# A change to a kernel

A Trainium2 kernel in raw Bass. Each change is traced through the code before it is run; then its result is given, and at the end why.

## The inputs

From the reference program:

~~~python
kernel_name = 'mk_xattn_ffn_d2_seqx_r4_4dfbb6'
~~~

The reference program's inputs, by name, type and shape:

~~~text
x: float32 [4, 512, 512]
ctx_2048: float32 [4, 512, 512]
L0_xattn_Wi: float32 [1536, 16]
L0_xattn_bi: float32 [16]
L0_xattn_Wf: float32 [1536, 16]
L0_xattn_bf: float32 [16]
L0_xattn_ln_scale: float32 [512]
L0_ffn_router_w: float32 [16, 512]
L0_ffn_e_bias: float32 [16]
L0_ffn_gate_up_proj: float32 [16, 384, 512]
L0_ffn_down_proj: float32 [16, 512, 192]
L0_ffn_shared_gate_w: float32 [192, 512]
L0_ffn_shared_up_w: float32 [192, 512]
L0_ffn_shared_down_w: float32 [512, 192]
L1_ffn_w_gate: float32 [2048, 512]
L1_ffn_w_up: float32 [2048, 512]
L1_ffn_w_down: float32 [512, 2048]
~~~

## The kernel

This version passes the check below. Parts that the changes do not touch are left out, as marked.

~~~python
from contextlib import ExitStack, contextmanager
from itertools import chain
import concourse.bass as bass
from concourse import mybir
F32 = mybir.dt.float32
F32R = mybir.dt.float32r
BF16 = mybir.dt.bfloat16
I32 = mybir.dt.int32
U32 = mybir.dt.uint32
ALU = mybir.AluOpType
ACT = mybir.ActivationFunctionType
AX = mybir.AxisListType
P = 128
B, S, E = 4, 512, 512
NT = B * S // P
CPB = S // P
KC = E // P
NH, DH = 16, 32
HPG = P // DH
NG = NH // HPG
V1 = DH + 1
QSCALE = float(DH) ** -0.5
EPS_LN, EPS_H = 1e-5, 1e-6
NEG = -1e30
NE, TOPK, FI = 16, 4, 192
FH = FI // 2
MT = 256
SHARED_T = B * S // MT
ROUTED_T = (TOPK * B * S + NE * (MT - 1)) // MT
ETILES = SHARED_T + ROUTED_T
HALVES = 2 * ETILES
SHARED_ROWS = SHARED_T * MT
ROWS = ETILES * MT
ZROWS = (ROWS - SHARED_ROWS) // NT
ZP = ZROWS // 8
assert ZP * 8 * NT == ROWS - SHARED_ROWS and ZP <= P
HID = 2048
BLK = 256
NBLK = HID // BLK
HCB = BLK // P
XSCALE = float(S) ** -0.5
QK = 6
X_STEPS = 18
MLSTM_STEPS = 11
class Steps:
    def __init__(self, eng, sem):
        self.eng, self.sem, self.base, self.n = eng, sem, 0, 0
    def __call__(self, ins):
        ins.then_inc(self.sem, 1)
        self.n += 1
        self.eng.wait_ge(self.sem, self.base + self.n)
    def tell(self, ins):
        ins.then_inc(self.sem, 1)
        self.n += 1
    def before(self, k):
        self.eng.wait_ge(self.sem, self.base + self.n - k)
    @contextmanager
    def loop(self, trips, per):
        start = self.base + self.n
        with self.eng.Fori(0, trips) as i:
            self.base, self.n = start + i * per, 0
            yield i
            assert self.n == per, (self.n, per)
        self.base, self.n = start + trips * per, 0
def done(n, credit=2):
    return n + 1 + credit
class Arena:
    def __init__(self, nc, at):
        self.nc, self.at = nc, at
    def __call__(self, name, shape, dt=F32):
        size = {BF16: 2}.get(dt, 4)
        for n in shape[1:]:
            size *= n
        t = self.nc.alloc_sbuf_tensor_at(name, shape, dt, offset=self.at)
        self.at += (size + 31) // 32 * 32
        assert self.at <= self.nc.sbuf_usable_end, (name, self.at)
        return t
def build(nc, x, ctx, ctxT, Wi, bi, Wf, bf, ln_scale, router_wT, e_bias, gate_upT, downT,
          w_gateT, w_upT, w_downT, out, stop=99):
    with ExitStack() as stack:
        def sem(name):
            return stack.enter_context(nc.semaphore(name))
        base = (nc.sbuf_base + 63) // 64 * 64
        keep = Arena(nc, base)
        X = keep("X", [P, NT, E])
        ident = keep("ident", [P, P])
        stats = keep("stats", [P, NT, 6])
        mv = keep("mv", [P, NT, 2])
        std = keep("std", [P, NT])
        rstd = keep("rstd", [P, NT])
        statsx = keep("statsx", [P, CPB, 6])
        mvx = keep("mvx", [P, CPB, 2])
        stdx = keep("stdx", [P, CPB])
        rstdx = keep("rstdx", [P, CPB])
        eps = keep("eps", [P, 2])
        slot = keep("slot", [P, NT, TOPK], U32)
        ck = keep("ck", [P, NT, TOPK])
        etab = keep("etab", [1, ETILES + 1], I32)
        pA, pB, pC, pD = [stack.enter_context(nc.psum_tensor(f"p{n}", [P, 2, 512], F32)) for n in "ABCD"]
        M_dram = nc.dram_tensor("M_dram", (P, S), F32, kind="Internal").ap()
        Xs = nc.dram_tensor("Xs", (ROWS, E), F32, kind="Internal").ap()
        Ys = nc.dram_tensor("Ys", (ROWS, E), F32, kind="Internal").ap()
        a1 = Arena(nc, keep.at)
        qT = a1("qT", [P, NT, KC, P])
# ... lines 105 to 116 left out
        IG = a1a("IG", [P, S])
        FG = a1a("FG", [P, S])
# ... lines 119 to 124 left out
        WQ = a1a("WQ", [P, S])
        WK = a1a("WK", [P, S])
        NR = a1a("NR", [P, S])
# ... lines 128 to 130 left out
        DG = a1a("DG", [P, CPB, P])
        a1b = Arena(nc, a1.at)
# ... lines 133 to 137 left out
        qs = a1b("qs", [P, 2, KC, P])
        qe = a1b("qe", [P, 2, NG, HPG, P])
        Dm = a1b("Dm", [P, 2, NH, P])
        Cm = a1b("Cm", [P, 2, NH, P])
        St = a1b("St", [P, NH, V1])
        stm = a1b("stm", [P, NH, V1])
        h1 = a1b("h1", [P, NH, V1])
        sq = a1b("sq", [P, NH, DH])
        hsum = a1b("hsum", [P, NH])
        den = a1b("den", [P, NT, NH])
        vsum = a1b("vsum", [P, NT, NH])
        rec = a1b("rec", [P, NT, NH])
        gain = a1b("gain", [P, NT, NH])
        a2 = Arena(nc, keep.at)
        xn2 = a2("xn2", [P, NT, E])
        xT2 = a2("xT2", [P, 2, KC, P])
        rw = a2("rw", [P, KC, NE])
        eb = a2("eb", [P, NE])
        sc = a2("sc", [P, NT, NE])
        sw = a2("sw", [P, NT, NE])
        eq = a2("eq", [P, NT, NE])
        oh = a2("oh", [P, TOPK, NT, NE])
# ... lines 160 to 201 left out
        G = a4("G", [P, CPB, TOPK + 1, E])
# ... lines 203 to 234 left out
        mv_ready, std_ready, qn_ready = sem("mv_ready"), sem("std_ready"), sem("qn_ready")
# ... lines 236 to 243 left out
        qs_ready, v1_ready, D_ready, sq_ready, hl_ready, std_h_ready = [sem(n) for n in ("qs_ready", "v1_ready", "D_ready", "sq_ready", "hl_ready", "std_h_ready")]
        qe_ready, kw_ready, arg_masked, St_ready, St_decayed = [sem(n) for n in ("qe_ready", "kw_ready", "arg_masked", "St_ready", "St_decayed")]
        xn2_ready, rout_loaded = sem("xn2_ready"), sem("rout_loaded")
        sc_done, sc_ready, sel_ready, pos_done = sem("sc_done"), sem("sc_ready"), sem("sel_ready"), sem("pos_done")
# ... lines 248 to 258 left out
        k_hi_x, k_lo_x, v_hi_x, v_lo_x = [sem(n) for n in ("k_hi_x", "k_lo_x", "v_hi_x", "v_lo_x")]
        mvx_ready, stdx_ready, qf_ready, q_hi_x, q_lo_x = [sem(n) for n in ("mvx_ready", "stdx_ready", "qf_ready", "q_hi_x", "q_lo_x")]
        s_done, s_sig, s_hi_x, s_lo_x, o_done, o_added = [sem(n) for n in ("s_done", "s_sig", "s_hi_x", "s_lo_x", "o_done", "o_added")]
        xn4_ready, fT_done, f_hi_ready, f_lo_ready = [sem(n) for n in ("xn4_ready", "fT_done", "f_hi_ready", "f_lo_ready")]
        fw_loaded = [sem(f"fw_loaded{p}") for p in range(2)]
        fw_hi, fw_lo = sem("fw_hi"), sem("fw_lo")
        fgu, fsg_ready, fh_ready, fh_hi_ready, fh_lo_ready, fdn, fadd, next_stats = [
            sem(n) for n in ("fgu", "fsg_ready", "fh_ready", "fh_hi_ready", "fh_lo_ready", "fdn", "fadd", "next_stats")]
        out_written = sem("out_written")
        mixed = sem("mixed")
        ENGINES = 5
        def stage_end(eng, k):
            eng.drain().then_inc(stage_done[k], 1)
            eng.wait_ge(stage_done[k], ENGINES)
        def bc(ap, shape):
            while len(ap.shape) < len(shape):
                ap = ap.unsqueeze(len(ap.shape))
            return ap.to_broadcast(shape)
        def flat(ap):
            return ap.rearrange("p a b -> p (a b)")
        def heads(ap):
            return ap.rearrange("p (h d) -> p h d", h=NH)
        def heads_of(t):
            return qT[:, bass.ds(t, 1)].rearrange("p o k n -> p (o k n)").rearrange("p (h d) -> p h d", h=NH)
        def mlstm_tiles(loop):
            with loop(B - 1) as i:
                for k in range(1, CPB + 1):
                    yield i, k, True
            for k in range(1, CPB):
                yield B - 1, k, False
        def where(i, k):
            return CPB * i + k, i + k // CPB, k % CPB, k % 2, 48 * (2 * i + k // 2 + 1)
        E_LOOPS = (HALVES - 2) // 4 - 1
        S_LOOPS = 2 * SHARED_T // 4 - 1
        KEPT = 2 * S_LOOPS - 1
        def shared_steps(eng):
            with eng.Fori(0, S_LOOPS) as i:
                for k in range(1, 5):
                    yield i, k, True
        def routed_steps(eng):
            with eng.Fori(S_LOOPS, E_LOOPS) as i:
                for k in range(1, 5):
                    yield i, k, True
            for k in range(1, HALVES - 4 * E_LOOPS):
                yield E_LOOPS, k, False
        def both_steps(eng):
            yield from shared_steps(eng)
            yield from routed_steps(eng)
        def weights_loaded(i, m):
            skipped = 0 if isinstance(i, int) and 2 * i + m < 2 else S_LOOPS - m % 2
            return 32 * (i + m // 2 + 1 - skipped)
        def batch_steps(loop):
            with loop(B - 1) as b:
                yield b, True
            yield B - 1, False
        UNITS = NBLK * B
        F_LOOPS = (UNITS - B) // 8
        def ffn_first():
            for k in range(1, B):
                yield 0, k, True
        def ffn_steps(eng):
            with eng.Fori(0, F_LOOPS) as i:
                for k in range(B, B + 8):
                    yield i, k, True
            for k in range(B, UNITS - 8 * F_LOOPS):
                yield F_LOOPS, k, False
        def tbank(i):
            return (pC, pD)[i // 2][:, i % 2]
        block = stack.enter_context(nc.Block())
        @block.sync
        def _(sp):
            def store_X():
                for b in range(B):
                    sp.dma_start(out[b].rearrange("(i p) f -> p i f", p=P), X[:, CPB * b:CPB * (b + 1), :]).then_inc(out_written, 16)
                sp.wait_ge(out_written, 16 * B)
# ... lines 334 to 356 left out
                    zrow = sp.snap(t * ZROWS + SHARED_ROWS)
                    sp.wait_ge(qk_done, done(NG * (t - 2) + 3, QK))
                    sp.dma_start(kT[:, p], ctxT[bass.ds(b, 1), :, c * P:(c + 1) * P].rearrange("o (k p) s -> p (o k) s", p=P)).then_inc(tile_loaded[p], 16)
                    sp.dma_start(cx[:, p], ctx[bass.ds(b, 1), c * P:(c + 1) * P, :].rearrange("o p f -> p (o f)")).then_inc(tile_loaded[p], 16)
                    sp.dma_start(Mb[:, p], M_dram[bass.ds(b * 32, NH), c * P:(c + 1) * P].unsqueeze(0).to_broadcast([P, NH, P])).then_inc(tile_loaded[p], 16)
                    sp.dma_start(Xs[bass.ds(zrow, ZROWS), :].rearrange("(r p) f -> p r f", p=ZP),
                                 zero[0:ZP, :].unsqueeze(1).to_broadcast([ZP, 8, E])).then_inc(zero_filled, 16)
            sp.wait_ge(zero_filled, 16 * NT)
            stage_end(sp, 1)
            if stop <= 1:
                store_X()
                return
            sp.dma_start(rw[:, :, :], router_wT.rearrange("(k p) e -> p k e", p=P)).then_inc(rout_loaded, 16)
            sp.dma_start(eb[:, :], e_bias.rearrange("(o f) -> o f", o=1).to_broadcast([P, NE])).then_inc(rout_loaded, 16)
            def load_rows(i, m):
                p, n = m % 2, 2 * i + m
                if not isinstance(i, int):
                    n = sp.snap(n)
                row, turned = n * MT, done(2 * n - 3, 3)
                sp.wait_ge(xT_e, turned)
                sp.sem_inc(sp_note, 1)
                sp.dma_start(xr[:, p], Xs[bass.ds(row, MT), :].rearrange("(q p) f -> p q f", p=P)).then_inc(xr_loaded[p], 16)
            def load_weights(i, m, e=None):
                p, n = m % 2, 2 * i + m
                if not isinstance(i, int):
                    n = sp.snap(n)
                for s in (gw_hi, gw_lo, dw_hi, dw_lo):
                    sp.wait_ge(s, done(n - 2))
                sp.sem_inc(sp_note, 1)
                if e is None:
                    e = sp.value_load(etab[0:1, bass.ds(n, 1)], min_val=0, max_val=NE)
                sp.dma_start(gu_raw[:, p], gate_upT[bass.ds(e, 1)].rearrange("o p k f -> p (o k) f")).then_inc(ew_loaded[p], 16)
                sp.dma_start(dn_raw[:, p], downT[bass.ds(e, 1)].rearrange("o p j f -> p (o j) f")).then_inc(ew_loaded[p], 16)
            def store_half(i, k):
                u, q = 4 * i + k, k % 2
                sp.wait_ge(y_e, done(u))
                sp.dma_start(Ys[bass.ds(u * P, P), :], yo[:, q]).then_inc(ys_written[q], 16)
            load_weights(0, 0, e=0)
            load_weights(0, 1, e=0)
            sp.wait_ge(xn2_ready, NT)
            sp.dma_start(Xs[0:SHARED_ROWS, :].rearrange("(t p) f -> p t f", p=P), xn2[:, :, :]).then_inc(shared_stored, 16)
            sp.wait_ge(shared_stored, 16)
            for m in range(3):
# ... lines 400 to 424 left out
            def load_k(b):
                sp.dma_start(cr[:, 0], ctx[bass.ds(b, 1)].rearrange("o (i p) f -> p (o i) f", p=P)).then_inc(k_loaded, 16)
            def load_v(b):
                sp.dma_start(cr[:, 1], ctxT[bass.ds(b, 1)].rearrange("o (k p) s -> p (o k) s", p=P)).then_inc(v_loaded, 16)
            def load_shared(b, i):
                sp.dma_start(G[:, i, TOPK, :], Ys[bass.ds((CPB * b + i) * P, P), :]).then_inc(gs_loaded[i], 16)
# ... lines 431 to 442 left out
            def load_block(i, p):
                blk = 2 * i + p
                sp.wait_ge(fw_hi, done(blk - 2))
                sp.wait_ge(fw_lo, done(blk - 2))
                for m, w in enumerate((w_gateT, w_upT, w_downT)):
                    sp.dma_start(w_raw[p][:, m], w[bass.ds(blk, 1)].rearrange("o p f -> p (o f)")).then_inc(fw_loaded[p], 16)
# ... lines 449 to 463 left out
        def _(pool):
# ... lines 465 to 492 left out
            def weighted_k(i, k):
                t, b, c, p, loads = where(i, k)
                if c < CPB - 1:
                    pool.wait_ge(tile_loaded[p], loads)
                    pool.wait_ge(qk_done, done(NG * (t - 2) + 3, QK))
                    pool.tensor_tensor(kw[:, p], heads(cx[:, p]), bc(tk[:, 1, c, bass.ds(b * 32, NH)], [P, NH, DH]),
                                       ALU.mult).then_inc(kw_ready, 1)
            def mask(i, k):
                t, b, c, p, loads = where(i, k)
                pool.wait_ge(arg_ready, done(t))
                pool.sem_inc(pool_note, 1)
                pool.affine_select(out=Dm[:, p], in_=Dm[:, p], compare_op=ALU.is_ge, fill=masked,
                                   base=0, pattern=[[0, NH], [1, P]], channel_multiplier=-1).then_inc(arg_masked, 1)
            def state(i, k):
                t, b, c, p, loads = where(i, k)
                if c < CPB - 1:
                    pool.wait_ge(inter_done, done(3 * b + c - 1))
                    if c > 0:
                        pool.tensor_tensor(St[:, :, :], St[:, :, :], bc(decB[:, c, bass.ds(b * 32, NH)], [P, NH, V1]),
                                           ALU.mult).then_inc(St_decayed, 1)
                        pool.wait_ge(St_decayed, 3 * b + c + 1)
                    pool.wait_ge(stm_ready, done(3 * b + c))
                    if c == 0:
                        pool.sem_inc(St_decayed, 1)
                        pool.tensor_copy(St[:, :, :], stm[:, :, :]).then_inc(St_ready, 1)
                    else:
                        pool.tensor_tensor(St[:, :, :], St[:, :, :], stm[:, :, :], ALU.add).then_inc(St_ready, 1)
            def scaled(i, k):
                t = CPB * i + k
                pool.wait_ge(sq_ready, done(t))
                pool.sem_inc(pool_note, 1)
                hc = heads_of(t)
                pool.tensor_tensor(hc, hc, heads(lnb[:, :]), ALU.mult).then_inc(hl_ready, 1)
            weighted_k(0, 0)
            mask(0, 0)
# ... lines 528 to 530 left out
            for i, k, looped in mlstm_tiles(lambda n: pool.Fori(0, n)):
                more = looped or CPB * i + k + 1 < NT
                if more:
                    weighted_k(i, k + 1)
                    mask(i, k + 1)
                scaled(i, k - 1)
                state(i, k)
            scaled(0, NT - 1)
            stage_end(pool, 1)
            if stop <= 1:
                return
            pool.memset(onesb[:, :], 1.0)
            pool.memset(tri[:, :], 1.0)
            pool.memset(d0[:, :, :], 1.0)
            pool.memset(ton[:, :], 1.0)
            pool.iota(iota256[:, :], [[MT, 8]], base=0, channel_multiplier=0, allow_small_or_imprecise_dtypes=True)
            pool.iota(iotan[:, :], [[1, ETILES + 1]], base=0, channel_multiplier=0, allow_small_or_imprecise_dtypes=True)
            steps(pool.iota(iotam[:, :], [[1, NE]], base=-99, channel_multiplier=0, allow_small_or_imprecise_dtypes=True))
            pool.affine_select(out=tri[:, :], in_=tri[:, :], compare_op=ALU.is_gt, fill=0.0,
                               base=0, pattern=[[1, P]], channel_multiplier=-1)
# ... lines 551 to 553 left out
            def gu_split(i, m):
                p, n = m % 2, 2 * i + m
                pool.wait_ge(gw_hi, done(n))
                pool.tensor_tensor(gu_lo[:, p], gu_raw[:, p], gu_hi[:, p].bitcast(F32), ALU.subtract).then_inc(gw_lo, 1)
            def dn_split(i, m):
                p, n = m % 2, 2 * i + m
                pool.wait_ge(dw_hi, done(n))
                pool.tensor_tensor(dn_lo[:, p], dn_raw[:, p], dn_hi[:, p].bitcast(F32), ALU.subtract).then_inc(dw_lo, 1)
# ... lines 562 to 568 left out
            for t in range(NT):
                for k in range(TOPK):
                    pool.indirect_dma_start(out=Xs, out_offset=bass.IndirectOffsetOnAxis(ap=slot[:, t, k:k + 1], axis=0),
                                            in_=xn2[:, t, :], in_offset=None).then_inc(xs_written, 16)
            gu_split(S_LOOPS, 1)
            for i, k, looped in routed_steps(pool):
# ... lines 575 to 579 left out
            def gather(b, tiles):
                for i in tiles:
                    t = CPB * b + i
                    if b >= 1:
                        pool.wait_ge(g_used, t - CPB + 1)
                    for k in range(TOPK):
                        pool.indirect_dma_start(out=G[:, i, k, :], out_offset=None, in_=Ys,
                                                in_offset=bass.IndirectOffsetOnAxis(ap=slot[:, t, k:k + 1], axis=0)).then_inc(g_loaded[i], 16)
# ... lines 588 to 597 left out
            def w_split(i, m):
                p, blk = m % 2, 2 * i + m
                pool.wait_ge(fw_hi, done(blk))
                pool.tensor_tensor(w_lo[p][:, :, :], w_raw[p][:, :, :], w_hi[p][:, :, :].bitcast(F32), ALU.subtract).then_inc(fw_lo, 1)
# ... lines 602 to 605 left out
            def h_split(i, k):
                for j in range(HCB):
                    pool.wait_ge(fh_hi_ready, done(HCB * (8 * i + k) + j))
                    pool.tensor_tensor(fh_lo[:, k % 2, j], fh[:, j], fh_hi[:, k % 2, j].bitcast(F32), ALU.subtract).then_inc(fh_lo_ready, 1)
# ... lines 610 to 615 left out
        def _(act):
# ... lines 617 to 619 left out
            steps = Steps(act, act_step)
            def std_of(tiles):
                return act.activation(std[:, tiles], mv[:, tiles, 1], ACT.Sqrt, bias=eps[:, 0:1])
            act.wait_ge(consts_ready, 1)
            for b in range(B):
                act.wait_ge(mv_ready, b + 1)
                std_of(slice(CPB * b, CPB * (b + 1))).then_inc(std_ready, 1)
                for k in range(KC):
                    act.wait_ge(xT_done, KC * b + k + 1)
                    act.activation(qT[:, CPB * b:CPB * (b + 1), k], (pA, pB)[k // 2][:, k % 2].rearrange("p (i n) -> p i n", n=P), ACT.Copy).then_inc(xT_kept, 1)
            act.wait_ge(gates_kept, B)
            steps(act.activation(t1[:, :], FG[:, :], ACT.Abs))
# ... lines 632 to 647 left out
            def prepare(i, k):
# ... lines 649 to 657 left out
                act.wait_ge(intra_done, done(t - 2))
                act.activation(v1[:, p, :, 0:DH], heads(cx[:, p]), ACT.Copy).then_inc(v1_ready, 1)
                act.wait_ge(arg_masked, done(t))
                act.activation(Dm[:, p], Dm[:, p], ACT.Exp).then_inc(D_ready, 1)
            def squares(i, k):
                t = CPB * i + k
                act.wait_ge(hc_ready, done(t))
                act.wait_ge(sq_used, done(t - 1))
                act.sem_inc(act_note, 1)
                act.activation(sq[:, :, :], heads_of(t), ACT.Square).then_inc(sq_ready, 1)
            prepare(0, 0)
            prepare(0, 1)
            for i, k, looped in mlstm_tiles(lambda n: act.Fori(0, n)):
                if looped or CPB * i + k + 1 < NT:
                    prepare(i, k + 1)
                squares(i, k - 1)
            squares(0, NT - 1)
            act.wait_ge(var_ready, 1)
            act.activation(flat(gain[:, :, :]), flat(vsum[:, :, :]), ACT.Sqrt).then_inc(std_h_ready, 1)
            stage_end(act, 1)
            if stop <= 1:
                return
            act.wait_ge(mv_ready, B + 1)
            std_of(slice(0, NT)).then_inc(std_ready, 1)
            for t in range(NT):
                act.wait_ge(xT_done, KC * B + t + 1)
                if t >= 2:
                    act.wait_ge(sc_done, t - 1)
                act.activation(flat(xT2[:, t % 2]), pA[:, t % 2], ACT.Copy).then_inc(xT_kept, 1)
            def gu_split(i, m):
                p, n = m % 2, 2 * i + m
                act.wait_ge(ew_loaded[p], weights_loaded(i, m))
                act.wait_ge(gu_e, done(2 * n - 3, 3))
                act.activation(gu_hi[:, p], gu_raw[:, p], ACT.Copy).then_inc(gw_hi, 1)
            def dn_split(i, m):
                p, n = m % 2, 2 * i + m
                act.wait_ge(ew_loaded[p], weights_loaded(i, m))
                act.wait_ge(dn_e, done(2 * n - 3, 3))
                act.activation(dn_hi[:, p], dn_raw[:, p], ACT.Copy).then_inc(dw_hi, 1)
            def x_split(i, k):
                u, q = 4 * i + k, k % 2
                act.wait_ge(xT_e, done(u, 3))
                act.wait_ge(gu_e, done(u - 2, 3))
                act.activation(flat(x_hi[:, q]), pA[:, q], ACT.Copy).then_inc(x_hi_e, 1)
            def silu(i, k):
                u, q = 4 * i + k, k % 2
                act.wait_ge(gu_e, done(u, 3))
                act.wait_ge(hh_e, done(u - 2))
                act.activation(sg[:, q], pB[:, q, 0:FI], ACT.Silu).then_inc(sg_e, 1)
            def h_split(i, k):
                u, q = 4 * i + k, k % 2
                act.wait_ge(hT_e, done(u))
                act.wait_ge(dn_e, done(u - 2, 3))
                act.activation(flat(h_hi[:, q]), pC[0:FH, q, 0:2 * P], ACT.Copy).then_inc(h_hi_e, 1)
            def y_keep(i, k):
                u, q = 4 * i + k, k % 2
                act.wait_ge(dn_e, done(u, 3))
                act.wait_ge(ys_written[q], 16 * (2 * i + k // 2 + 1))
                act.activation(yo[:, q], pD[:, q], ACT.Copy).then_inc(y_e, 1)
            def step(i, k, looped):
                h_split(i, k - 1)
                if looped or 4 * i + k + 1 < HALVES:
                    x_split(i, k + 1)
            def step_end(i, k):
                silu(i, k)
                y_keep(i, k - 1)
            for m in range(2):
                gu_split(0, m)
                dn_split(0, m)
            for s in (gw_hi, dw_hi):
                act.wait_ge(s, done(1))
                act.sem_inc(s, KEPT)
            act.wait_ge(sc_done, NT)
            act.activation(flat(sc[:, :, :]), pC[:, 0, 0:NT * NE], ACT.Sigmoid).then_inc(sc_ready, 1)
            x_split(0, 0)
            x_split(0, 1)
            silu(0, 0)
            for i, k, looped in shared_steps(act):
                step(i, k, looped)
                step_end(i, k)
            gu_split(S_LOOPS, 1)
            for i, k, looped in routed_steps(act):
                step(i, k, looped)
# ... lines 741 to 748 left out
            def k_split(b):
                act.wait_ge(k_loaded, 16 * (b + 1))
                act.activation(k_hi[:, :, :], cr[:, 0], ACT.Copy).then_inc(k_hi_x, 1)
            def v_split(b):
                act.wait_ge(v_loaded, 16 * (b + 1))
                act.activation(v_hi[:, :, :], cr[:, 1], ACT.Copy).then_inc(v_hi_x, 1)
            def q_split(b):
                act.wait_ge(mvx_ready, b + 1)
                act.activation(stdx[:, :], mvx[:, :, 1], ACT.Sqrt, bias=eps[:, 0:1]).then_inc(stdx_ready, 1)
                act.wait_ge(qf_ready, b + 1)
                act.activation(q_hi[:, :, :], qf[:, :, :], ACT.Copy).then_inc(q_hi_x, 1)
# ... lines 760 to 762 left out
            for b, more in batch_steps(lambda n: act.Fori(0, n)):
                for n in range(KC):
                    act.wait_ge(s_done, KC * b + n + 1)
                    act.activation(sf[:, n], pA[:, n % 2], ACT.Sigmoid, scale=XSCALE).then_inc(s_sig, 1)
                    act.wait_ge(s_sig, done(KC * b + n))
                    act.activation(s_hi[:, n], sf[:, n], ACT.Copy).then_inc(s_hi_x, 1)
# ... lines 769 to 773 left out
            def w_split(i, m):
                p, blk = m % 2, 2 * i + m
                act.wait_ge(fw_loaded[p], 48 * (i + m // 2 + 1))
                act.wait_ge(fdn, done(4 * (4 * blk - 5) + 3, 20))
                act.activation(w_hi[p][:, :, :], w_raw[p][:, :, :], ACT.Copy).then_inc(fw_hi, 1)
            w_split(0, 0)
            stage_end(act, 4)
            if stop <= 4:
                return
            act.wait_ge(mv_ready, B + 2)
            std_of(slice(0, NT)).then_inc(std_ready, 1)
            def f_split(g):
                for i in range(CPB):
                    t = CPB * g + i
                    act.wait_ge(fT_done, t + 1)
                    act.activation(f_hi[:, :, t * P:(t + 1) * P], tbank(i).rearrange("p (k n) -> p k n", k=KC), ACT.Copy).then_inc(f_hi_ready, 1)
            def gated(i, k):
                v = 8 * i + k
                for j in range(HCB):
                    act.wait_ge(fgu, done(HCB * v + j))
                    act.wait_ge(fh_ready, done(HCB * v + j - 2))
                    act.activation(fsg[:, j], pA[:, j], ACT.Silu).then_inc(fsg_ready, 1)
                for j in range(HCB):
                    act.wait_ge(fh_ready, done(HCB * v + j))
                    act.wait_ge(fdn, done(4 * (v - 2) + 3, 20))
                    act.activation(fh_hi[:, k % 2, j], fh[:, j], ACT.Copy).then_inc(fh_hi_ready, 1)
# ... lines 800 to 813 left out
        def _(dve):
# ... lines 815 to 818 left out
            def gates_keep(b):
                dve.wait_ge(gates_done, b + 1)
                dve.tensor_scalar(IG[32 * b:32 * b + NH, :], pC[0:NH, b % 2], gb[0:NH, 0:1], None, ALU.add)
                dve.tensor_scalar(FG[32 * b:32 * b + NH, :], pC[32:32 + NH, b % 2], gb[32:32 + NH, 0:1], None, ALU.add).then_inc(gates_kept, 1)
            def f_split(g):
                for i in range(CPB):
                    t = CPB * g + i
                    dve.wait_ge(f_hi_ready, t + 1)
                    ts = slice(t * P, (t + 1) * P)
                    dve.tensor_tensor(f_lo[:, :, ts], tbank(i).rearrange("p (k n) -> p k n", k=KC), f_hi[:, :, ts].bitcast(F32),
                                      ALU.subtract).then_inc(f_lo_ready, 1)
            def stats_of(t):
                steps(dve.bn_stats(stats[:, t, :], X[:, t, :]))
                return dve.bn_aggr(mv[:, t, :], stats[:, t, :])
            def normed(dst, t):
                return dve.tensor_scalar(dst, X[:, t, :], mv[:, t, 0:1], rstd[:, t:t + 1], ALU.subtract, ALU.mult)
            dve.wait_ge(small_loaded, 80)
            dve.tensor_tensor(wg[:, KC:2 * KC, :], wg[:, KC:2 * KC, :], wg[:, 2 * KC:, :], ALU.add).then_inc(wg_ready, 1)
            for b in range(B):
                dve.wait_ge(x_loaded[b], 16)
                for i in range(CPB):
                    ins = stats_of(CPB * b + i)
                ins.then_inc(mv_ready, 1)
                dve.wait_ge(mv_ready, b + 1)
                dve.wait_ge(std_ready, b + 1)
                steps(dve.reciprocal(rstd[:, CPB * b:CPB * (b + 1)], std[:, CPB * b:CPB * (b + 1)]))
                if b >= 2:
# ... lines 846 to 856 left out
            steps(dve.tensor_tensor(Aq[:, :], IG[:, :], Fc[:, :], ALU.subtract))
            dve.tensor_tensor_scan(Mq[:, :], onesf[:, :], Aq[:, :], -3e38, ALU.mult, ALU.max).then_inc(aM_ready, 1)
            dve.wait_ge(aM_ready, 1)
            dve.tensor_tensor(t2[:, :], Fc[:, :], Mq[:, :], ALU.add)
            dve.tensor_copy(mprev[:, 0:1], Mq[:, 0:1])
            dve.tensor_copy(mprev[:, 1:CPB], Mq[:, P - 1:S - P:P])
            dve.tensor_scalar(mneg[:, :], Mq[:, P - 1:S:P], -1.0, None, ALU.mult).then_inc(aM_ready, 1)
            dve.wait_ge(exps_ready, 1)
            for c in range(CPB):
# ... lines 866 to 869 left out
            def exponents(i, k):
                t, b, c, p, loads = where(i, k)
                dve.wait_ge(tile_loaded[p], loads)
                dve.tensor_tensor(Dm[:, p], bc(tk[:, 3, c, bass.ds(b * 32, NH)], [P, NH, P]), Mb[:, p], ALU.subtract).then_inc(arg_ready, 1)
            def weights(i, k, groups):
                t, b, c, p, loads = where(i, k)
                dve.wait_ge(D_ready, done(t))
                dve.wait_ge(intra_done, done(t - 2))
                for j in groups:
                    dve.wait_ge(qk_done, done(NG * t + j, QK))
                    dve.tensor_tensor(Cm[:, p, HPG * j:HPG * (j + 1), :], Dm[:, p, HPG * j:HPG * (j + 1), :],
                                      pA[:, j % 2].rearrange("p (i s) -> p i s", i=HPG), ALU.mult).then_inc(C_ready, 1)
            def state_part(i, k):
                t, b, c, p, loads = where(i, k)
                if c < CPB - 1:
                    dve.wait_ge(st_done, done(3 * b + c))
                    dve.wait_ge(St_ready, done(3 * b + c - 1))
                    dve.tensor_tensor(stm[:, :, :].rearrange("p (j h) e -> p j (h e)", j=2), pD[:, :, 0:8 * V1],
                                      mask264[:, :, :].rearrange("p h e -> p (h e)").unsqueeze(1).to_broadcast([P, 2, 8 * V1]),
                                      ALU.mult).then_inc(stm_ready, 1)
            OUT = pB[:, :, 0:8 * V1].rearrange("p j (h e) -> p j h e", e=V1)
            INT = pC[:, :, 0:8 * V1].rearrange("p j (h e) -> p j h e", e=V1)
            H1 = h1[:, :, :].rearrange("p (j h) e -> p j h e", j=2)
            def gather_heads(i, k):
                t, b, c, p, loads = where(i, k)
                cols = bass.ds(b * 32, NH)
                dve.wait_ge(intra_done, done(t))
                if c == 0:
                    dve.tensor_copy(H1, OUT).then_inc(h1_read, 1)
                else:
                    dve.wait_ge(inter_done, done(3 * b + c - 1))
                    wq = tk[:, 0, c, cols].rearrange("p (j h) -> p j h", j=2).unsqueeze(3).to_broadcast([P, 2, 8, V1])
                    steps(dve.tensor_tensor(H1, INT, wq, ALU.mult))
                    dve.tensor_tensor(H1, H1, OUT, ALU.add).then_inc(h1_read, 1)
            def center(i, k):
                t, b, c, p, loads = where(i, k)
                dve.wait_ge(h1_read, done(t))
                steps(dve.tensor_reduce(hsum[:, :], h1[:, :, 0:DH], AX.X, ALU.add))
                dve.scalar_tensor_tensor(out=heads_of(t), in0=bc(hsum[:, :], [P, NH, DH]), scalar=-1.0 / DH, in1=h1[:, :, 0:DH],
                                         op0=ALU.mult, op1=ALU.add).then_inc(hc_ready, 1)
                steps(dve.tensor_copy(den[:, bass.ds(t, 1), :].rearrange("p o h -> p (o h)"), h1[:, :, DH]))
            def variance(i, k):
                t = CPB * i + k
                dve.wait_ge(sq_ready, done(t))
                dve.tensor_reduce(vsum[:, bass.ds(t, 1), :].rearrange("p o h -> p (o h)"), sq[:, :, :], AX.X, ALU.add).then_inc(sq_used, 1)
# ... lines 915 to 935 left out
            steps(dve.tensor_tensor(den4, den4, nrm, ALU.max))
            steps(dve.tensor_scalar(dn, dn, EPS_H, None, ALU.add))
            steps(dve.reciprocal(rc, dn))
            steps(dve.tensor_tensor(dn, rc, rc, ALU.mult))
            steps(dve.scalar_tensor_tensor(out=vs, in0=vs, scalar=1.0 / DH, in1=dn, op0=ALU.mult, op1=ALU.mult))
            dve.tensor_scalar(vs, vs, EPS_H, None, ALU.add).then_inc(var_ready, 1)
            dve.wait_ge(std_h_ready, 1)
            steps(dve.reciprocal(vs, gn))
            steps(dve.tensor_tensor(gn, rc, vs, ALU.mult))
            dve.wait_ge(hl_ready, done(NT - 1))
            for t in range(NT):
                hy = flat(qT[:, t]).rearrange("p (h d) -> p h d", h=NH)
                steps(dve.tensor_tensor(hy, hy, bc(gain[:, t, :], [P, NH, DH]), ALU.mult))
                dve.tensor_tensor(X[:, t, :], X[:, t, :], flat(qT[:, t]), ALU.add).then_inc(mixed, 1)
            dve.wait_ge(mixed, NT)
            stage_end(dve, 1)
            if stop <= 1:
                return
            for t in range(NT):
                ins = stats_of(t)
            ins.then_inc(mv_ready, 1)
            dve.wait_ge(mv_ready, B + 1)
            dve.wait_ge(std_ready, B + 1)
            steps(dve.reciprocal(rstd[:, :], std[:, :]))
            for t in range(NT):
                normed(xn2[:, t, :], t).then_inc(xn2_ready, 1)
            dve.wait_ge(rout_loaded, 32)
            dve.wait_ge(consts_ready, 3)
            dve.wait_ge(sc_ready, 1)
            steps(dve.tensor_tensor(sw[:, :, :], sc[:, :, :], eb[:, :].unsqueeze(1).to_broadcast([P, NT, NE]), ALU.add))
            iot = iotam[:, :].unsqueeze(1).to_broadcast([P, NT, NE])
            for k in range(TOPK):
                steps(dve.tensor_reduce(mx[:, :], sw[:, :, :], AX.X, ALU.max))
                steps(dve.tensor_tensor(eq[:, :, :], sw[:, :, :], bc(mx[:, :], [P, NT, NE]), ALU.is_equal))
                steps(dve.tensor_tensor(eq[:, :, :], eq[:, :, :], iot, ALU.mult))
                steps(dve.tensor_reduce(ix[:, :], eq[:, :, :], AX.X, ALU.min))
                steps(dve.tensor_tensor(oh[:, k], iot, bc(ix[:, :], [P, NT, NE]), ALU.is_equal))
                steps(dve.scalar_tensor_tensor(out=flat(sw[:, :, :]), in0=flat(oh[:, k]), scalar=NEG, in1=flat(sw[:, :, :]),
                                               op0=ALU.mult, op1=ALU.add))
# ... lines 975 to 1003 left out
            def x_split(i, k):
                u, q = 4 * i + k, k % 2
                dve.wait_ge(x_hi_e, done(u))
                dve.tensor_tensor(flat(x_lo[:, q]), pA[:, q], flat(x_hi[:, q]).bitcast(F32), ALU.subtract).then_inc(x_lo_e, 1)
            def gate(i, k):
                u, q = 4 * i + k, k % 2
                dve.wait_ge(sg_e, done(u))
                dve.wait_ge(hT_e, done(u - 2))
                dve.tensor_tensor(hh[:, q], sg[:, q], pB[:, q, FI:2 * FI], ALU.mult).then_inc(hh_e, 1)
            def h_split(i, k):
                u, q = 4 * i + k, k % 2
                dve.wait_ge(h_hi_e, done(u))
                dve.tensor_tensor(flat(h_lo[:, q]), pC[0:FH, q, 0:2 * P], flat(h_hi[:, q]).bitcast(F32), ALU.subtract).then_inc(h_lo_e, 1)
            x_split(0, 0)
            x_split(0, 1)
# ... lines 1019 to 1026 left out
            def token_rows(t):
                return X[:, bass.ds(t, 1), :].rearrange("p o f -> p (o f)")
# ... lines 1029 to 1044 left out
            def measure(b):
                dve.wait_ge(g_used, CPB * (b + 1))
                dve.sem_inc(dve_note, 1)
                for i in range(CPB):
                    ins = dve.bn_stats(statsx[:, i, :], token_rows(CPB * b + i))
                steps(ins)
                dve.sem_inc(dve_note, 1)
                for i in range(CPB):
                    ins = dve.bn_aggr(mvx[:, i, :], statsx[:, i, :])
                ins.then_inc(mvx_ready, 1)
            def norm(b):
                dve.wait_ge(mvx_ready, b + 1)
                dve.wait_ge(stdx_ready, b + 1)
                steps(dve.reciprocal(rstdx[:, :], stdx[:, :]))
                for i in range(CPB):
                    ins = dve.tensor_scalar(qf[:, i, :], token_rows(CPB * b + i), mvx[:, i, 0:1], rstdx[:, i:i + 1], ALU.subtract, ALU.mult)
                ins.then_inc(qf_ready, 1)
            def q_split(b):
                dve.wait_ge(q_hi_x, b + 1)
                dve.tensor_tensor(q_lo[:, :, :], qf[:, :, :], q_hi[:, :, :].bitcast(F32), ALU.subtract).then_inc(q_lo_x, 1)
            def add_x(b, tiles):
                for i in tiles:
                    dve.wait_ge(o_done, done(CPB * b + i))
                    dve.tensor_tensor(token_rows(CPB * b + i), token_rows(CPB * b + i), pB[:, i % 2], ALU.add).then_inc(o_added, 1)
            def stats_next(b, tiles):
                dve.wait_ge(o_added, done(CPB * b + tiles[-1]))
                dve.sem_inc(dve_note, 1)
                for i in tiles:
                    dve.bn_stats(stats[:, bass.ds(CPB * b + i, 1), :].rearrange("p o f -> p (o f)"), token_rows(CPB * b + i)).then_inc(next_stats, 1)
            combine(0, range(0, 2))
            combine(0, range(2, CPB))
# ... lines 1076 to 1094 left out
                    q_split(b + 1)
                stats_next(b, range(3, CPB))
            dve.wait_ge(next_stats, NT)
            for t in range(NT):
                ins = dve.bn_aggr(mv[:, t, :], stats[:, t, :])
            ins.then_inc(mv_ready, 1)
            stage_end(dve, 4)
            if stop <= 4:
                return
            dve.wait_ge(mv_ready, B + 2)
            dve.wait_ge(std_ready, B + 2)
            steps(dve.reciprocal(rstd[:, :], std[:, :]))
            def norm_f(g):
                if g >= 1:
                    dve.wait_ge(fT_done, CPB * g)
                for i in range(CPB):
                    normed(xn4[:, i], CPB * g + i).then_inc(xn4_ready, 1)
            def gate_f(i, k):
                for j in range(HCB):
                    w = HCB * (8 * i + k) + j
                    dve.wait_ge(fsg_ready, done(w))
                    dve.wait_ge(fh_lo_ready, done(w - 2))
                    dve.tensor_tensor(fh[:, j], fsg[:, j], pB[:, j], ALU.mult).then_inc(fh_ready, 1)
            def add_f(i, k):
                v = 8 * i + k
                for tt in range(CPB):
                    t = CPB * (k % 4) + tt
                    dve.wait_ge(fdn, done(4 * v + tt, 20))
                    dve.tensor_tensor(X[:, t, :], X[:, t, :], (pC, pD)[tt // 2][:, tt % 2], ALU.add).then_inc(fadd, 1)
            for g in range(2):
                norm_f(g)
# ... lines 1126 to 1140 left out
        def _(pe):
# ... lines 1142 to 1147 left out
            def product3(out_, pairs):
                n = len(pairs)
                for c, ((ah, al), (bh, bl)) in enumerate(pairs):
                    pe.matmul(out_, ah, bh, start=c == 0, stop=False)
                    pe.matmul(out_, ah, bl, start=False, stop=False)
                    ins = pe.matmul(out_, al, bh, start=False, stop=c == n - 1)
                return ins
# ... lines 1155 to 1178 left out
            pe.wait_ge(dg_ready, 1)
            pe.matmul(pC[:, 0], onesf[:, 0:P], flat(DG[:, :, :]), start=True, stop=True).then_inc(tok_done, 1)
            stage_end(pe, 0)
            def products(i, k):
                t, b, c, p, loads = where(i, k)
                pe.wait_ge(tile_loaded[p], loads)
                pe.wait_ge(qe_ready, done(t))
                for j in range(NG):
                    pe.wait_ge(C_ready, done(NG * t + j - 2))
                    pe.matmul(pA[:, j % 2], kT[:, p, j], flat(qe[:, p, j]), start=True, stop=True).then_inc(qk_done, 1)
                    if j == 1:
                        state_products(i, k)
                for h in range(NH):
                    if h % HPG == 0:
                        pe.wait_ge(C_ready, done(NG * t + h // HPG))
                    ins = pe.matmul(pB[:, h // 8, h % 8 * V1:(h % 8 + 1) * V1], Cm[:, p, h, :], v1[:, p, h, :], start=True, stop=True)
                ins.then_inc(intra_done, 1)
            def state_products(i, k):
# ... lines 1197 to 1207 left out
                if c < CPB - 1:
                    pe.wait_ge(kw_ready, done(3 * b + c))
                    pe.wait_ge(stm_ready, done(3 * b + c - 1))
                    for j in range(NG):
                        ins = pe.matmul(pD[:, j // 2, j % 2 * w:(j % 2 + 1) * w], flat(kw[:, p, HPG * j:HPG * (j + 1), :]),
                                        flat(v1[:, p, HPG * j:HPG * (j + 1), :]), start=True, stop=True)
                    ins.then_inc(st_done, 1)
            products(0, 0)
            for i, k, looped in mlstm_tiles(lambda n: pe.Fori(0, n)):
                products(i, k)
            stage_end(pe, 1)
            if stop <= 1:
                return
            def scores(t):
                pe.wait_ge(xT_kept, KC * B + t + 1)
                for k in range(KC):
                    ins = pe.matmul(pC[:, 0, t * NE:(t + 1) * NE], xT2[:, t % 2, k], rw[:, k, :], start=k == 0, stop=k == KC - 1)
                ins.then_inc(sc_done, 1)
            pe.wait_ge(rout_loaded, 32)
            for t in range(NT):
                pe.wait_ge(xn2_ready, t + 1)
                if t >= 2:
                    pe.wait_ge(xT_kept, KC * B + t - 1)
# ... lines 1231 to 1238 left out
            for t in range(NT):
                pe.matmul(pC[:, 1, t * NE:(t + 1) * NE], tri[:, :], selb[:, t, :], start=True, stop=True)
            pe.matmul(pC[:, 1, 256:512], onesb[:, :], flat(selb[:, :, :]), start=True, stop=True).then_inc(pos_done, 1)
            def x_turn(i, k):
                u, q, wp = 4 * i + k, k % 2, k // 2 % 2
                pe.wait_ge(xr_loaded[wp], 16 * (i + k // 4 + 1))
                pe.wait_ge(x_lo_e, done(u - 2))
                for c in range(KC):
                    ins = pe.transpose(pA[:, q, c * P:(c + 1) * P], xr[:, wp, q, c * P:(c + 1) * P], ident[:, :])
                ins.then_inc(xT_e, 1)
            def gate_up(i, k):
                u, q, wp, n = 4 * i + k, k % 2, k // 2 % 2, 2 * i + k // 2
                pe.wait_ge(x_lo_e, done(u))
                pe.wait_ge(gw_lo, done(n))
                pe.wait_ge(hh_e, done(u - 2))
                product3(pB[:, q, 0:2 * FI], [((x_hi[:, q, c], x_lo[:, q, c]), (gu_hi[:, wp, c], gu_lo[:, wp, c])) for c in range(KC)]).then_inc(gu_e, 1)
            def h_turn(i, k):
                u, q = 4 * i + k, k % 2
                pe.wait_ge(hh_e, done(u))
                pe.wait_ge(h_lo_e, done(u - 2))
                for c in range(2):
                    ins = pe.transpose(pC[0:FH, q, c * P:(c + 1) * P], hh[:, q, c * FH:(c + 1) * FH], ident[:, :])
                ins.then_inc(hT_e, 1)
            def down(i, k):
                u, q, wp, n = 4 * i + k, k % 2, k // 2 % 2, 2 * i + k // 2
                pe.wait_ge(h_lo_e, done(u))
                pe.wait_ge(dw_lo, done(n))
                pe.wait_ge(y_e, done(u - 2))
                product3(pD[:, q], [((h_hi[:, q, c], h_lo[:, q, c]), (dn_hi[:, wp, c], dn_lo[:, wp, c])) for c in range(2)]).then_inc(dn_e, 1)
# ... lines 1268 to 1295 left out
            def f_turn(g):
                for i in range(CPB):
                    t = CPB * g + i
                    pe.wait_ge(xn4_ready, t + 1)
                    if g == 1:
                        pe.wait_ge(f_lo_ready, t - CPB + 1)
                    if g >= 3:
                        pe.wait_ge(fadd, done(4 * (g - 3) + i, 4))
                    for c in range(KC):
                        ins = pe.transpose(tbank(i)[:, c * P:(c + 1) * P], xn4[:, i, c * P:(c + 1) * P], ident[:, :])
                    ins.then_inc(fT_done, 1)
            def gate_up_f(i, k):
                v, wp, tok = 8 * i + k, k // 4 % 2, slice(k % 4 * 512, (k % 4 + 1) * 512)
                pe.wait_ge(fw_lo, done(2 * i + k // 4))
                for j in range(HCB):
                    pe.wait_ge(fh_ready, done(HCB * v + j - 2))
                    for m, bank in ((0, pA[:, j]), (1, pB[:, j])):
                        def w(t_, c):
                            return t_[wp][:, m, c * BLK + j * P:c * BLK + (j + 1) * P]
                        ins = product3(bank, [((w(w_hi, c), w(w_lo, c)), (f_hi[:, c, tok], f_lo[:, c, tok])) for c in range(KC)])
                    ins.then_inc(fgu, 1)
            def down_f(i, k):
                v, q, wp = 8 * i + k, k % 2, k // 4 % 2
                pe.wait_ge(fh_lo_ready, done(HCB * v + HCB - 1))
                for tt in range(CPB):
                    pe.wait_ge(fadd, done(4 * v + tt - 4, 4))
                    cols = slice(tt * P, (tt + 1) * P)
                    product3((pC, pD)[tt // 2][:, tt % 2],
                             [((fh_hi[:, q, j, cols], fh_lo[:, q, j, cols]),
                               (w_hi[wp][:, 2, j * 512:(j + 1) * 512], w_lo[wp][:, 2, j * 512:(j + 1) * 512])) for j in range(HCB)]).then_inc(fdn, 1)
# ... lines 1326 to 1344 left out
def kernel(**inputs):
    import numpy as np
    import concourse.bacc as bacc
    from concourse.bass_utils import run_bass_kernel_spmd
    arrays = layout(inputs)
    nc = bacc.Bacc("TRN2", target_bir_lowering=False, num_devices=1)
    args = [nc.dram_tensor(n, a.shape, mybir.dt.from_np(a.dtype), kind="ExternalInput").ap() for n, a in arrays.items()]
    out = nc.dram_tensor("out", (B, S, E), F32, kind="ExternalOutput").ap()
    build(nc, *args, out)
    return run_bass_kernel_spmd(nc, [arrays], core_ids=[0]).results[0]["out"]
# ... lines 1355 to 1372 left out
~~~

## The check

Each version is built for the chip and then run in the instruction-level simulator with its race detector on. The run must end, and the outputs must be finite and agree with the reference within bounds. A version can fail by a data race, a semaphore race, a deadlock, NaN or inf, wrong values, a read of memory that it has not written, or a refusal by the build. The simulator fills memory that was never written with NaN and refuses most reads of bytes that still belong to an earlier tile.

## Change 1, to the kernel above

~~~diff
--- before.py
+++ after.py
@@ -88,6 +88,7 @@
         mv = keep("mv", [P, NT, 2])
         std = keep("std", [P, NT])
         rstd = keep("rstd", [P, NT])
+        gain = keep("gain", [P, NT, NH])
         statsx = keep("statsx", [P, CPB, 6])
         mvx = keep("mvx", [P, CPB, 2])
         stdx = keep("stdx", [P, CPB])
@@ -147,7 +148,6 @@
         den = a1b("den", [P, NT, NH])
         vsum = a1b("vsum", [P, NT, NH])
         rec = a1b("rec", [P, NT, NH])
-        gain = a1b("gain", [P, NT, NH])
         a2 = Arena(nc, keep.at)
         xn2 = a2("xn2", [P, NT, E])
         xT2 = a2("xT2", [P, 2, KC, P])
@@ -265,7 +265,7 @@
         fgu, fsg_ready, fh_ready, fh_hi_ready, fh_lo_ready, fdn, fadd, next_stats = [
             sem(n) for n in ("fgu", "fsg_ready", "fh_ready", "fh_hi_ready", "fh_lo_ready", "fdn", "fadd", "next_stats")]
         out_written = sem("out_written")
-        mixed = sem("mixed")
+        scaled_heads, mixed = sem("scaled_heads"), sem("mixed")
         ENGINES = 5
         def stage_end(eng, k):
             eng.drain().then_inc(stage_done[k], 1)
@@ -363,9 +363,6 @@
                                  zero[0:ZP, :].unsqueeze(1).to_broadcast([ZP, 8, E])).then_inc(zero_filled, 16)
             sp.wait_ge(zero_filled, 16 * NT)
             stage_end(sp, 1)
-            if stop <= 1:
-                store_X()
-                return
             sp.dma_start(rw[:, :, :], router_wT.rearrange("(k p) e -> p k e", p=P)).then_inc(rout_loaded, 16)
             sp.dma_start(eb[:, :], e_bias.rearrange("(o f) -> o f", o=1).to_broadcast([P, NE])).then_inc(rout_loaded, 16)
             def load_rows(i, m):
@@ -537,8 +534,11 @@
                 state(i, k)
             scaled(0, NT - 1)
             stage_end(pool, 1)
-            if stop <= 1:
-                return
+            for g in range(1, B):
+                gs = slice(CPB * g, CPB * (g + 1))
+                pool.wait_ge(scaled_heads, g + 1)
+                pool.wait_ge(mixed, g)
+                pool.tensor_tensor(flat(X[:, gs, :]), flat(X[:, gs, :]), flat(xn2[:, gs, :]), ALU.add).then_inc(mixed, 1)
             pool.memset(onesb[:, :], 1.0)
             pool.memset(tri[:, :], 1.0)
             pool.memset(d0[:, :, :], 1.0)
@@ -675,11 +675,10 @@
             act.wait_ge(var_ready, 1)
             act.activation(flat(gain[:, :, :]), flat(vsum[:, :, :]), ACT.Sqrt).then_inc(std_h_ready, 1)
             stage_end(act, 1)
-            if stop <= 1:
-                return
-            act.wait_ge(mv_ready, B + 1)
-            std_of(slice(0, NT)).then_inc(std_ready, 1)
             for t in range(NT):
+                if t % CPB == 0:
+                    act.wait_ge(mv_ready, B + 1 + t // CPB)
+                    std_of(slice(t, t + CPB)).then_inc(std_ready, 1)
                 act.wait_ge(xT_done, KC * B + t + 1)
                 if t >= 2:
                     act.wait_ge(sc_done, t - 1)
@@ -721,14 +720,14 @@
             def step_end(i, k):
                 silu(i, k)
                 y_keep(i, k - 1)
+            act.wait_ge(sc_done, NT)
+            act.activation(flat(sc[:, :, :]), pC[:, 0, 0:NT * NE], ACT.Sigmoid).then_inc(sc_ready, 1)
             for m in range(2):
                 gu_split(0, m)
                 dn_split(0, m)
             for s in (gw_hi, dw_hi):
                 act.wait_ge(s, done(1))
                 act.sem_inc(s, KEPT)
-            act.wait_ge(sc_done, NT)
-            act.activation(flat(sc[:, :, :]), pC[:, 0, 0:NT * NE], ACT.Sigmoid).then_inc(sc_ready, 1)
             x_split(0, 0)
             x_split(0, 1)
             silu(0, 0)
@@ -780,7 +779,7 @@
             stage_end(act, 4)
             if stop <= 4:
                 return
-            act.wait_ge(mv_ready, B + 2)
+            act.wait_ge(mv_ready, 2 * B + 1)
             std_of(slice(0, NT)).then_inc(std_ready, 1)
             def f_split(g):
                 for i in range(CPB):
@@ -942,23 +941,37 @@
             dve.wait_ge(std_h_ready, 1)
             steps(dve.reciprocal(vs, gn))
             steps(dve.tensor_tensor(gn, rc, vs, ALU.mult))
-            dve.wait_ge(hl_ready, done(NT - 1))
-            for t in range(NT):
-                hy = flat(qT[:, t]).rearrange("p (h d) -> p h d", h=NH)
-                steps(dve.tensor_tensor(hy, hy, bc(gain[:, t, :], [P, NH, DH]), ALU.mult))
-                dve.tensor_tensor(X[:, t, :], X[:, t, :], flat(qT[:, t]), ALU.add).then_inc(mixed, 1)
-            dve.wait_ge(mixed, NT)
             stage_end(dve, 1)
-            if stop <= 1:
-                return
-            for t in range(NT):
-                ins = stats_of(t)
-            ins.then_inc(mv_ready, 1)
-            dve.wait_ge(mv_ready, B + 1)
-            dve.wait_ge(std_ready, B + 1)
-            steps(dve.reciprocal(rstd[:, :], std[:, :]))
-            for t in range(NT):
-                normed(xn2[:, t, :], t).then_inc(xn2_ready, 1)
+            def gained(g):
+                gs = slice(CPB * g, CPB * (g + 1))
+                hy = xn2[:, gs, :].rearrange("p c (h d) -> p c h d", h=NH)
+                dve.tensor_tensor(hy, hy, bc(gain[:, gs, :], [P, CPB, NH, DH]), ALU.mult).then_inc(scaled_heads, 1)
+            def stats_r(g):
+                dve.wait_ge(mixed, g + 1)
+                for i in range(CPB):
+                    ins = dve.bn_stats(stats[:, CPB * g + i, :], X[:, CPB * g + i, :])
+                steps(ins)
+                for i in range(CPB):
+                    ins = dve.bn_aggr(mv[:, CPB * g + i, :], stats[:, CPB * g + i, :])
+                ins.then_inc(mv_ready, 1)
+            def norm_r(g):
+                gs = slice(CPB * g, CPB * (g + 1))
+                dve.wait_ge(mv_ready, B + 1 + g)
+                dve.wait_ge(std_ready, B + 1 + g)
+                steps(dve.reciprocal(rstd[:, gs], std[:, gs]))
+                for t in range(CPB * g, CPB * (g + 1)):
+                    normed(xn2[:, t, :], t).then_inc(xn2_ready, 1)
+            gained(0)
+            dve.wait_ge(scaled_heads, 1)
+            dve.tensor_tensor(flat(X[:, 0:CPB, :]), flat(X[:, 0:CPB, :]), flat(xn2[:, 0:CPB, :]), ALU.add).then_inc(mixed, 1)
+            gained(1)
+            stats_r(0)
+            gained(2)
+            norm_r(0)
+            gained(3)
+            for g in range(1, B):
+                stats_r(g)
+                norm_r(g)
             dve.wait_ge(rout_loaded, 32)
             dve.wait_ge(consts_ready, 3)
             dve.wait_ge(sc_ready, 1)
@@ -1101,8 +1114,8 @@
             stage_end(dve, 4)
             if stop <= 4:
                 return
-            dve.wait_ge(mv_ready, B + 2)
-            dve.wait_ge(std_ready, B + 2)
+            dve.wait_ge(mv_ready, 2 * B + 1)
+            dve.wait_ge(std_ready, 2 * B + 1)
             steps(dve.reciprocal(rstd[:, :], std[:, :]))
             def norm_f(g):
                 if g >= 1:
@@ -1216,8 +1229,6 @@
             for i, k, looped in mlstm_tiles(lambda n: pe.Fori(0, n)):
                 products(i, k)
             stage_end(pe, 1)
-            if stop <= 1:
-                return
             def scores(t):
                 pe.wait_ge(xT_kept, KC * B + t + 1)
                 for k in range(KC):
~~~

### Trace

1. The hunks in order.
   - `gain` (16·16·4 = 1024 B) moves from `a1b` to `keep`.
   - A semaphore `scaled_heads` is added beside `mixed`.
   - Several `stop <= 1` exits go.
   - Pool gains three adds into X after stage 1, reading `xn2`.
   - ACT takes the router's std per group of four tiles.
   - ACT's Sigmoid of the scores moves above the first weight splits.
   - The final `mv_ready`/`std_ready` thresholds become 2B+1.
   - DVE's gain multiply and X add move past `stage_end(dve, 1)`, renamed to `xn2`, with group functions `gained`, `stats_r`, `norm_r`. The wait on `hl_ready` and the wait `mixed >= NT` go.

2. Space. `keep` grows by 1024 B, so every arena starting at `keep.at` shifts by that much; `a1b` loses the same amount and stays level. The later arenas' totals sit in omitted lines, so no sum can be formed. Growth is small. `Arena` would assert on overflow; nothing printed suggests one.

3. Which bytes does `gained(0)` read? No instruction has written `xn2` under that name yet. `a1 = Arena(nc, keep.at)` allocates `qT` [P, 16, 4, 128] first: 16·4·128·4 = 32768 B. `a2 = Arena(nc, keep.at)` allocates `xn2` [P, 16, 512] first: 32768 B. No `keep` allocation comes between the printed `keep.at` uses, and `etab` ends the keep list, so both start at one offset. `heads_of(t)` flattens (k n) into h·32+d inside tile t; `xn2[:, t]` viewed as (h d) gives offset t·512 + h·32 + d. The addresses are identical, element by element. The bytes were written by `center` on DVE and `scaled` on Pool. These are fixed-address tensors rather than pool tiles, so the read returns initialized head values. Nothing printed gives fixed-address names an ownership rule, though this remains the unusual access.

4. Does the removed `hl_ready` wait leave Pool's last `scaled(0, NT - 1)` unordered? Pool issues it, then `eng.drain().then_inc(stage_done[k], 1)`, and DVE waits for 5 increments. The Trainium skill's PSUM page says to put the increment on a drain for a standalone barrier, since the drain waits for the engine to go fully idle. Every `scaled` write has therefore landed before `gained(0)`.

5. Does anything overwrite those bytes or `gain` after stage 1? `gain` is in `keep`; its last writer is `steps(dve.tensor_tensor(gn, rc, vs, ALU.mult))`, which is waited for before the stage end (the definition of `gn` is left out). SP loads `rw`, `eb` and weights, ACT writes `xT2`, Pool writes its constants. `rw`, `eb` and `xT2` follow `xn2` in `a2`. The weight buffers must coexist with `xn2`, because Pool scatters from it after the weights have been loaded. The groups of `xn2` are written only by the new code and `norm_r`.

6. Operand shapes. `hy` is [P, 4, 16, 32] with steps 512, 32, 1; `bc(gain[:, gs, :], ...)` unsqueezes once and broadcasts with step 0. That is three free dimensions, the count `gather_heads` already gives a `tensor_tensor`, and (c, h) merges in both operands. Pool's adds are [P, 2048] F32, all SBUF, on the same partitions, so no core reads another core's partitions. All inputs start at partition 0.

7. Semaphores `scaled_heads` and `mixed` run by hand.
   - DVE `gained(0)` makes scaled_heads 1; DVE waits for 1, adds group 0, mixed becomes 1.
   - `gained(1)` makes 2. Pool g=1 waits for scaled_heads 2 and mixed 1, adds X[4:8], mixed becomes 2.
   - Pool g=2 waits for 3 and 2, making mixed 3; g=3 waits for 4 and 3, making mixed 4.
   
   Could a DVE and a Pool increment of `mixed` meet one wait interchangeably? Pool's first increment is behind `mixed >= 1`, which only DVE supplies, and each later value is ordered in a chain. The value 2 can only mean group 1.

8. Races over X and `xn2`. `stats_r(0)` waits for mixed 1 and reads X[0:4]; Pool at that time writes X[4:8]. `gained(2)` writes xn2[8:12] while Pool reads xn2[4:8]. `norm_r(2)` overwrites xn2[8:12] only after `stats_r(2)` has waited for mixed 3, hence after Pool's add has read it. In the last group, `norm_r(3)` stands behind mixed 4. For group 0 the add and its overwrite are both on DVE, separated by the mixed 1 wait.

9. Inside `stats_r` four `bn_stats` go out and only the last is waited for by `steps(ins)`. Does slot 0 of `stats` reach `bn_aggr` stale? The Trainium skill's DVE page warns that a same-engine read after write needs a semaphore, and says an intervening DVE op also removes the stale read; the skill's PSUM page gives VectorE strict FIFO. The last instruction's completion wait stands after all four, with slots 0 to 2 older still. `mv` is protected by `mv_ready` before `normed`; `rstd` by `steps` on the reciprocal.

10. `mv_ready` and `std_ready`. Stage 0 leaves both at 4. Group g makes mv_ready 5+g; ACT at t = 0, 4, 8, 12 waits for 5, 6, 7, 8, because B + 1 + t // CPB matches. std_ready becomes 5 to 8, and `norm_r(g)` waits for B+1+g. Before `stage_end(dve, 4)` the `bn_aggr` run makes mv_ready 9 = 2B+1; ACT waits for 9 and makes std_ready 9, which DVE expects. The counts agree.

11. Is there a cycle at a group boundary? ACT reaches t=4 after keeping t=3, needing xT_done 16+4 and sc_done 2. PE transposes t=3 after xn2_ready 4 (all of `norm_r(0)`) and xT_kept 18 (ACT's t=1). Scores 0 and 1 need only xT_kept 17 and 18; the exact interleaving of `scores` is left out, but the old loop demanded the same progress before ACT's t=3. ACT then takes std for group 1 on mv_ready 6; DVE produces it after `norm_r(0)`, which needs std_ready 5 only, plus mixed 2 from Pool. Pool depends on DVE's `gained(1)`, already issued. At t=12 the needs are mv_ready 8 and mixed 4, supplied since `gained(3)` precedes the g loop. No edge returns.

12. Moving Sigmoid up. ACT now waits for sc_done 16 before `gu_split(0, 0)`. Does PE's last score need those splits? It needs `xT_kept` from ACT's earlier loop, `rw`, and `xn2`. SP issues both first weight loads before its xn2_ready wait and does not hold up the norms. Pool's mixing precedes any `gw_hi` wait. The `KEPT` increments retain their order after the splits. Sigmoid reads pC bank 0 after all scores; PE's position products go to bank 1, and `h_turn` into bank 0 needs `hh_e`, downstream of ACT's later `silu`. No bank overlap appears.

13. Removed stops do not matter with `stop=99`. The value computed is still X + h·gain, then the same statistics and norm; the adds merely swap engines.

14. Weighing: ordering, counts, shapes and values close on the printed lines. The riskiest access is `gained(0)` reading `xn2` over bytes written as `qT`; equal arena starts, equal layouts and the drained `stage_end` close it. Remaining risk is an unseen space limit, unseen interleaving in PE's score loop, or a refusal of the aliased read. The forecast is a pass.

Verdict before the run: it passes the check (chance of passing: 85 in 100).

### Result

The version read memory that it had not written, or went out of bounds.

~~~text
RuntimeError: Attempt to read data for sbuf tensor xn2_108 (id: 65) accessed memory that's potentially conflicting with
  - qT_64 (line 74, 
~~~

## Trying a fix

The message says that a read named `xn2_108` (id 65) meets bytes still attributed to `qT_64`. Its line 74 is the `alloc_sbuf_tensor_at` call in `Arena` and belongs to the `qT` entry; the rest is cut. `a1` and `a2` both start at `keep.at`, and each first tensor takes 32768 B, so the bytes coincide. Only `qT` was written there: `center` and `scaled` use `heads_of`. The changed `gained` then reads `hy` from `xn2` before `norm_r` writes that name. Step 3 saw the alias and wrongly allowed it. Head values must be read as `qT` until `norm_r(g)` replaces them. Changing both operands of the multiply and both kinds of X add keeps the proven in-place form; the DVE and Pool adds carry the same slip.

~~~diff
--- before.py
+++ after.py
@@ -539,5 +539,5 @@
                 pool.wait_ge(scaled_heads, g + 1)
                 pool.wait_ge(mixed, g)
-                pool.tensor_tensor(flat(X[:, gs, :]), flat(X[:, gs, :]), flat(xn2[:, gs, :]), ALU.add).then_inc(mixed, 1)
+                pool.tensor_tensor(flat(X[:, gs, :]), flat(X[:, gs, :]), qT[:, gs].rearrange("p c k n -> p (c k n)"), ALU.add).then_inc(mixed, 1)
             pool.memset(onesb[:, :], 1.0)
             pool.memset(tri[:, :], 1.0)
@@ -945,5 +945,5 @@
             def gained(g):
                 gs = slice(CPB * g, CPB * (g + 1))
-                hy = xn2[:, gs, :].rearrange("p c (h d) -> p c h d", h=NH)
+                hy = qT[:, gs].rearrange("p c k n -> p c (k n)").rearrange("p c (h d) -> p c h d", h=NH)
                 dve.tensor_tensor(hy, hy, bc(gain[:, gs, :], [P, CPB, NH, DH]), ALU.mult).then_inc(scaled_heads, 1)
             def stats_r(g):
@@ -964,5 +964,5 @@
             gained(0)
             dve.wait_ge(scaled_heads, 1)
-            dve.tensor_tensor(flat(X[:, 0:CPB, :]), flat(X[:, 0:CPB, :]), flat(xn2[:, 0:CPB, :]), ALU.add).then_inc(mixed, 1)
+            dve.tensor_tensor(flat(X[:, 0:CPB, :]), flat(X[:, 0:CPB, :]), qT[:, 0:CPB].rearrange("p c k n -> p (c k n)"), ALU.add).then_inc(mixed, 1)
             gained(1)
             stats_r(0)
~~~

Every read of head values now uses the name that wrote them, and `norm_r` writes `xn2` before its later readers. Addresses, counts and space stay the same. `norm_r(0)` writes `xn2` before `gained(3)` and possibly before Pool reads later `qT` groups; this needs ownership to go by bytes, not by whole tensor. The groups are disjoint, so that should hold. A hidden later ordering fault is the other risk, and a pass remains likely. Chance of passing: 85 in 100.

The patched version passed the check.

The run confirms that the three edits together cure the fault for the check; none was tested alone, and no chip ran them. Nothing of the change's split or overlap is given up. "the DVE and Pool adds carry the same slip" is false: `gained` had already written those groups as `xn2`. They needed editing because `gained` now writes `qT`. So "must be read as `qT`" is too strong: an `xn2` output was open.

## Why change 1 failed

The check's text decides the case: it refuses most reads of bytes that still belong to an earlier tile, and the message applies this to two names placed at fixed offsets. Within `gained`, the first write under `xn2` is the output of the same instruction and comes after its read. The message names tensors, not an instruction; `gained(0)` is likely, because both kinds of X add wait on `scaled_heads`.

Before the change, the gain multiply and the X add both used `qT[:, t]`, and the only printed write of `xn2` was the one through `normed`.

A chip has only addresses. On the printed layout the old view named the same elements, and the stage-end drains had landed the writes, so it would likely read the right values (not run). The patch changes names, not addresses or order: the program does the same work on the same bytes, so the patch only quiets the check, and by the code no hardware fault stood behind it.

On a chip. Only the checker objects to this; by the code and the pages no harm to the result on a chip follows (not run).

The trace in hindsight. Step 3 reached the place and closed it wrongly. It computed the overlap, noted that nothing had been written as `xn2`, and then said that "Nothing printed gives fixed-address names an ownership rule". The check's own text does, and the trace took it to cover only pool tiles.

Step 14 named this access as the riskiest, yet closed it with layout and the drain, which settle the value and the order but not whose bytes they are. The counts in steps 7 and 10 hold. In the patched version `norm_r(0)` writes group 0 as `xn2` before `gained(3)` reads group 3 as `qT`, and the check accepts it. That fits ownership by bytes rather than by whole tensor.

To carry over. When a change moves a read from one name to another over the same fixed-address bytes, check which name last wrote them: in this simulator equal offsets, equal layout and a drained barrier do not make the read legal.
